# A change to a kernel

A Trainium2 kernel in raw Bass. Each change is traced through the code before it is run; then its result is given, and at the end why.

## The inputs

From the reference program:

~~~python
kernel_name = 'mk_seq_postln_d1_jaxref_r4_cc93b3'
_drawn_inputs = setup_inputs
def setup_inputs(seed: int=0):
    np.random.seed(seed)
    _w = jnp.asarray
    def _L0_attn_setup():
        import jax, jax.numpy as jnp
        import numpy as np
        FILTER_ORDER = 64
        def _pos_embedding(seq_len, dim):
            position = jnp.arange(seq_len, dtype=jnp.float32)[:, None]
            div_term = jnp.exp(jnp.arange(0, dim, 2, dtype=jnp.float32) * (-jnp.log(10000.0) / dim))
            ang = position * div_term
            pe = jnp.zeros((seq_len, dim), dtype=jnp.float32)
            pe = pe.at[:, 0::2].set(jnp.sin(ang))
            pe = pe.at[:, 1::2].set(jnp.cos(ang))
            return pe
        key = jax.random.key(seed)
        k1, k2, k3 = jax.random.split(key, 3)
        B, L, D = (4, 1024, 256)
        x = jax.random.normal(k1, (B, L, D), dtype=jnp.float32)
        W1 = jax.random.normal(k2, (FILTER_ORDER, D), dtype=jnp.float32) * (1.0 / np.sqrt(FILTER_ORDER))
        b1 = jnp.zeros((D,), dtype=jnp.float32)
        W2 = jax.random.normal(k3, (D, D), dtype=jnp.float32) * (1.0 / np.sqrt(D))
        b2 = jnp.zeros((D,), dtype=jnp.float32)
        return {'x': x, 'W1': W1, 'b1': b1, 'W2': W2, 'b2': b2}
    _L0_attn_in = _L0_attn_setup()
    def _L0_ffn_setup():
        import jax, jax.numpy as jnp
        import numpy as np
        NUM_EXPERTS = 8
        TOP_K = 2
        CAPACITY_FACTOR = 1.25
        key = jax.random.key(seed)
        ks = jax.random.split(key, 5)
        B, S, D, H, E = (4, 512, 256, 512, NUM_EXPERTS)
        scale = 0.02
        return {'x': jax.random.normal(ks[0], (B, S, D), dtype=jnp.float32), 'gate_w': jax.random.normal(ks[1], (E, D), dtype=jnp.float32) * scale, 'gate_proj_w': jax.random.normal(ks[2], (E, H, D), dtype=jnp.float32) * scale, 'up_proj_w': jax.random.normal(ks[3], (E, H, D), dtype=jnp.float32) * scale, 'down_proj_w': jax.random.normal(ks[4], (E, D, H), dtype=jnp.float32) * scale}
    _L0_ffn_in = _L0_ffn_setup()
    _d = {'L0_attn_x': _L0_attn_in['x'], 'L0_attn_W1': _L0_attn_in['W1'], 'L0_attn_b1': _L0_attn_in['b1'], 'L0_attn_W2': _L0_attn_in['W2'], 'L0_attn_b2': _L0_attn_in['b2'], 'L0_ffn_gate_w': _L0_ffn_in['gate_w'], 'L0_ffn_gate_proj_w': _L0_ffn_in['gate_proj_w'], 'L0_ffn_up_proj_w': _L0_ffn_in['up_proj_w'], 'L0_ffn_down_proj_w': _L0_ffn_in['down_proj_w']}
    _x0 = _d['L0_attn_x']
    _d['L0_attn_x'] = jax.random.normal(jax.random.fold_in(jax.random.key(seed), 1), (2, 2048, 256), dtype=_x0.dtype)
    del _x0
    return _d
def setup_inputs(seed=0):
    import zlib
    import numpy as np
    out = dict(_drawn_inputs(seed))
    spreads = {'L0_attn_b1': (0.0, 0.1), 'L0_attn_b2': (0.0, 0.1)}
    factors = {'L0_ffn_gate_w': 4.017,
     'L0_ffn_gate_proj_w': 3.601,
     'L0_ffn_up_proj_w': 3.581,
     'L0_ffn_down_proj_w': 3.575}
    for name, (base, spread) in spreads.items():
        noise = np.random.default_rng([zlib.crc32(name.encode()), seed]).standard_normal(out[name].shape)
        drawn = base * np.exp(spread * noise) if base else spread * noise
        out[name] = jnp.asarray(drawn.astype(out[name].dtype))
    for name, factor in factors.items():
        out[name] = (out[name] * factor).astype(out[name].dtype)
    return out
~~~

## The kernel

This version passes the check below. Parts that the changes do not touch are left out, as marked.

~~~python
from contextlib import ExitStack
import numpy as np
import concourse.bass as bass
from concourse import mybir
P = 128
B, L, D = 2, 2048, 256
T = B * L
NI = T // P
NB = NI // B
FO = 64
N1, N2 = L // P, P
GD = P // N1
LG = 8
LOADS = D // GD // LG
FILLS = D // GD // 2
CH = 32
NCH = D // CH
E, H, K = 8, 512, 2
CAP = int(1.25 * T / E)
RT = CAP // P
HALF = CAP // 2
ROWS = E * CAP
YS = 8
ZR = 4
DC, HC = D // P, H // P
WPART = DC * H
WSCALE = 16.0
EPS = 1e-5
OUT_OF_RANGE = 32768.0
F32 = mybir.dt.float32
F16 = mybir.dt.float16
U32 = mybir.dt.uint32
ALU = mybir.AluOpType
ACT = mybir.ActivationFunctionType
X = mybir.AxisListType.X
def constants():
# ... lines 37 to 48 left out
    across = np.zeros((GD, N1, N1, 2, GD))
# ... lines 50 to 54 left out
    forward, inverse = np.zeros((N1, P, 3, P)), np.zeros((N1, P, 3, P))
# ... lines 56 to 67 left out
    back = np.zeros((4, N1, 2, 2, N1, 4, 2))
# ... lines 69 to 71 left out
            back[q, :, 1, h, :, q, h] = -np.sin(th).T
    c["back"] = back.reshape(P, 2 * P).astype(f)
    c["ident"] = np.eye(P, dtype=f)
    c["below"] = np.triu(np.ones((P, P)), 1).astype(f)
    rows = np.zeros((P, K * E * NB + E + E))
    mask = np.ones((K * E, NB))
    mask[:, 0] = 0
    rows[:, 0:K * E * NB] = mask.reshape(-1)
    rows[:, K * E * NB:K * E * NB + E] = np.arange(E) * CAP - 1
    rows[:, K * E * NB + E:] = E - np.arange(E)
    c["rows"] = rows.astype(f)
    return c
def build(nc, xT, W1, b1, W2, b2, gateT, experts, posT, across, forward, inverse, back, ident, below, rows, out):
    fil_dram = nc.dram_tensor("fil_dram", (D, L), F32, kind="Internal").ap()
    xg_dram = [nc.dram_tensor(f"xg{k}_dram", (ROWS, D), F32, kind="Internal").ap() for k in range(K)]
    y_dram = [nc.dram_tensor(f"y{k}_dram", (ROWS, D), F32, kind="Internal").ap() for k in range(K)]
    ctx = ExitStack()
    with ctx:
        def sem(name):
            return ctx.enter_context(nc.semaphore(name))
        def sb(stack, name, shape, dt=F32):
            return stack.enter_context(nc.sbuf_tensor(name, shape, dt))
        xn = sb(ctx, "xn", [P, NI, D])
        c_ident = sb(ctx, "c_ident", [P, P])
        c_below = sb(ctx, "c_below", [P, P])
        c_rows = sb(ctx, "c_rows", [P, K * E * NB + 2 * E])
        c_ones = sb(ctx, "c_ones", [P, P])
        c_gate = sb(ctx, "c_gate", [P, DC, E])
# ... lines 100 to 141 left out
        yg = [sb(moe, f"yg{s}", [P, D]) for s in range(YS)]
        run = ExitStack()
        wst = [sb(run, f"wst{s}", [P, WPART]) for s in range(2)]
        xg = [sb(run, f"xg{s}", [P, RT, D]) for s in range(2)]
        xth = [sb(run, f"xth{s}", [P, DC, CAP], F16) for s in range(2)]
        xtl = [sb(run, f"xtl{s}", [P, DC, CAP], F16) for s in range(2)]
        ah = [sb(run, f"ah{s}", [P, HC, CAP], F16) for s in range(2)]
        al = [sb(run, f"al{s}", [P, HC, CAP], F16) for s in range(2)]
        s32 = [sb(run, f"s32_{s}", [P, HALF]) for s in range(2)]
        a32 = [sb(run, f"a32_{s}", [P, HALF]) for s in range(2)]
        ysb = [sb(run, f"ysb{s}", [P, RT, D]) for s in range(2)]
        run.close()
        fin = [sb(moe, f"fin{u}", [P, YS, D]) for u in range(2)]
        moe.close()
        ps = ctx.enter_context(nc.psum_tensor("ps", [P, 8, 512], F32))
        in_filter, in_across, in_back, in_const = (sem(n) for n in ("in_filter", "in_across", "in_back", "in_const"))
        in_ring = [sem(f"in_ring{s}") for s in range(2)]
        in_mats = [sem(f"in_mats{s}") for s in range(4)]
        fil_stored = [sem(f"fil_stored{c}") for c in range(DC)]
        zero_stored = sem("zero_stored")
        put_done = [sem(f"put_done{k}") for k in range(K)]
        in_xg = [sem(f"in_xg{s}") for s in range(2)]
        in_w = [sem(f"in_w{s}") for s in range(2)]
        y_stored = [sem(f"y_stored{s}") for s in range(2)]
        in_yg = [sem(f"in_yg{s}") for s in range(YS)]
# ... lines 167 to 174 left out
        cols_turned, xts_done, logits_full, normed, gsum_full = (sem(n) for n in ("cols_turned", "xts_done", "logits_full", "normed", "gsum_full"))
        r_step, e_ready, e_done, tot_ready, base_full, idx_ready, gate_done = (sem(n) for n in (
            "r_step", "e_ready", "e_done", "tot_ready", "base_full", "idx_ready", "gate_done"))
        xt_full, xth_done, xtl_done = sem("xt_full"), sem("xth_done"), sem("xtl_done")
        wh_done, wl_done = sem("wh_done"), sem("wl_done")
        gu_full, s_done, a_done, ah_done, al_done = (sem(n) for n in ("gu_full", "s_done", "a_done", "ah_done", "al_done"))
        y_full, y_done = sem("y_full"), sem("y_done")
        yg_used = sem("yg_used")
        fin_step, fin_sq, fin_scale, fin_done = (sem(n) for n in ("fin_step", "fin_sq", "fin_scale", "fin_done"))
        XT_PER = (RT + 1) // 2
        Q_PER = 2 * HC
        TURNED = (4, 5, 7)
        TURNS_AT = {1: (0, 1), 3: (2,)}
        src_x = xT.rearrange("b (s g p) (n m) -> b s (p n) g m", s=LOADS, g=LG, n=N1)
        src_f = fil_dram.rearrange("(s g p) (n m) -> s (p n) g m", s=LOADS, g=LG, n=N1)
        xg_v = [t.rearrange("(n j p) d -> n p j d", j=RT, p=P) for t in xg_dram]
# ... lines 191 to 193 left out
        def x1_columns(t, j4, s):
            return t[:, :, bass.ds(8 * GD * j4 + s * 2 * GD, 2 * GD)].rearrange("p k (g d) -> p k g d", g=2)
        block = ctx.enter_context(nc.Block())
        @block.sync
        def _(sp):
            for dst, src in ((w1[:, :], W1), (bias[:, 0, :], b1), (pos[:, :], posT), (w2[:, :, :], W2), (bias[:, 1, :], b2)):
                sp.dma_start(dst, src).then_inc(in_filter, 16)
            sp.dma_start(c_across[:, :], across).then_inc(in_across, 16)
            def load_ring(m, l2, s, src):
                sp.wait_ge(x1_full, 4 * (LOADS * m + 2 * l2 + s) + 4)
                sp.dma_start(ring[s][:, :, :], src[2 * l2 + s]).then_inc(in_ring[s], 16)
            def load_mats(s, k, both=True):
                sp.dma_start(matf[s].rearrange("p m h c -> p (m h c)"), forward[k]).then_inc(in_mats[s], 16)
                if both:
                    sp.dma_start(mati[s].rearrange("p m c -> p (m c)"), inverse[k]).then_inc(in_mats[s], 16)
# ... lines 209 to 217 left out
            with sp.Fori(1, N1 // 4) as k4:
                for s in range(4):
                    sp.wait_ge(fwd_full, 4 * k4 + s - 3)
                    load_mats(s, 4 * k4 + s, both=False)
            for s in range(4):
                sp.wait_ge(fwd_full, N1 + s - 3)
                load_mats(s, s)
            for s in range(2):
                load_ring(2, 0, s, src_x[1])
            with sp.Fori(1, N1 // 4) as k4:
                for s in range(4):
                    sp.wait_ge(z_full, 4 * k4 + s - 3)
                    load_mats(s, 4 * k4 + s)
            for s in range(2):
                load_ring(2, 1, s, src_x[1])
            with sp.Fori(0, N1 // 4) as k4:
                for s in range(4):
                    sp.wait_ge(z_full, N1 + 4 * k4 + s - 3)
                    load_mats(s, 4 * k4 + s)
            def load_rows(s, k, e):
                n = k * E + e
                sp.wait_ge(xt_full, XT_PER * (n + 1))
                sp.dma_start(xg[s][:, :, :], xg_v[k][e]).then_inc(in_xg[s], 16)
            def load_weights(e, parity):
                for j in range(3):
                    s = (3 * parity + j) % 2
                    sp.wait_ge(wl_done, 3 * e + j + 1)
                    sp.dma_start(wst[s][:, :], experts[e, :, j * WPART:(j + 1) * WPART]).then_inc(in_w[s], 16)
            def store_y(s, k, e):
                n = k * E + e
                sp.wait_ge(y_done, 2 + RT * (n + 1))
                sp.dma_start(y_v[k][e], ysb[s][:, :, :]).then_inc(y_stored[s], 16)
            sp.wait_ge(gate_done, 1)
            load_weights(0, 0)
            sp.wait_ge(put_done[0], 16 * NI)
            load_rows(0, 0, 0)
            load_rows(1, 0, 1)
            load_rows(0, 0, 2)
            load_weights(1, 1)
            with sp.Fori(0, (E - 4) // 2) as e2:
                e = 2 * e2 + 1
                for s in (1, 0):
                    load_rows(s, 0, e + (1 - s) + 2)
                    load_weights(e + (1 - s) + 1, 1 - s)
                    store_y(1 - s, 0, e + (1 - s) - 1)
            load_rows(1, 0, E - 1)
            load_weights(E - 2, 0)
            store_y(0, 0, E - 4)
            sp.wait_ge(put_done[1], 16 * NI)
            load_rows(0, 1, 0)
            load_weights(E - 1, 1)
            store_y(1, 0, E - 3)
            load_rows(1, 1, 1)
            store_y(0, 0, E - 2)
            load_rows(0, 1, 2)
            store_y(1, 0, E - 1)
            with sp.Fori(0, (E - 4) // 2) as e2:
                e = 2 * e2 + 1
                for s in (1, 0):
                    load_rows(s, 1, e + (1 - s) + 2)
                    store_y(1 - s, 1, e + (1 - s) - 1)
            load_rows(1, 1, E - 1)
            for e in range(E - 4, E):
                store_y(e % 2, 1, e)
            for b in range(B):
                with sp.Fori(0, NB // 4) as g:
                    sp.wait_ge(fin_done, 2 * YS + b * NB + 4 * (g + 1))
                    sp.dma_start(out_v[b, :, bass.ds(4 * g, 4), :], xn[:, bass.ds(b * NB + 4 * g, 4), :]).then_inc(out_stored, 16)
            sp.wait_ge(out_stored, 16 * (NI // 4))
        @block.gpsimd
        def _(pool):
            nc.gpsimd.memset(zeros[:, :], 0.0).then_inc(zeros_set, 1)
            nc.gpsimd.memset(c_ones[:, :], 1.0).then_inc(zeros_set, 1)
            pool.wait_ge(zeros_set, 2)
            for k in range(K):
                with pool.Fori(0, ROWS // P // ZR) as n:
                    pool.wait_ge(fwd_full, k * N1 + n + 4)
                    pool.dma_start(xg_zero[k][n], zeros[:, :]).then_inc(zero_stored, 16)
            pool.wait_ge(zero_stored, 16 * K * (ROWS // P // ZR))
            for b in range(B):
                pool.wait_ge(normed, NB * (b + 1))
                pool.wait_ge(idx_ready, b + 1)
                for k in range(K):
                    for i in range(b * NB, (b + 1) * NB):
                        nc.gpsimd.indirect_dma_start(
                            xg_dram[k][:, :], bass.IndirectOffsetOnAxis(ap=idx_put[:, k, i:i + 1], axis=0), xn[:, i, :], None,
                            bounds_check=ROWS - 1, oob_is_err=False).then_inc(put_done[k], 16)
            pool.sem_inc(yg_used, YS)
            for k in range(K):
                for s in range(2):
                    pool.wait_ge(y_stored[s], 16 * (E // 2) * (k + 1) + 16)
                for i in range(NI):
                    pool.wait_ge(yg_used, k * NI + i + 1)
                    nc.gpsimd.indirect_dma_start(
                        yg[i % YS][:, :], None, y_dram[k][:, :],
                        bass.IndirectOffsetOnAxis(ap=idx_get[:, k, i:i + 1], axis=0)).then_inc(in_yg[i % YS], 16)
        @block.scalar
        def _(act):
# ... lines 316 to 327 left out
            for n in range(DC * 4):
# ... lines 329 to 331 left out
                if n % 4 == 3:
                    act.wait_ge(f_done, n + 1)
                    act.wait_ge(tap_done, n // 4 + 1)
                    act.dma_start(fil_dram[(n // 4) * P:(n // 4 + 1) * P, :], fT[:, n // 4, :]).then_inc(fil_stored[n // 4], 16)
            act.dma_start(c_back[:, :, :], back.rearrange("p (h m) -> p h m", h=2)).then_inc(in_back, 16)
            for dst, src in ((c_ident[:, :], ident), (c_below[:, :], below), (c_rows[:, :], rows), (c_gate[:, :, :], gateT)):
                act.dma_start(dst, src).then_inc(in_const, 16)
            def keep_x1(m, buf):
                with act.Fori(0, FILLS // 4) as j4:
                    for s in range(4):
                        act.wait_ge(x1_full, 8 + FILLS * m + 4 * j4 + s + 1)
                        nc.scalar.activation(x1_columns(buf[0], j4, s), ps[:, s, :].rearrange("p (g k d) -> p k g d", g=2, d=GD),
                                             ACT.Copy).then_inc(x1h_done, 1)
            zv = z.rearrange("p c k -> p k c")
            def keep_z(b, k, s):
                act.wait_ge(z_full, b * N1 + k + 1)
                nc.scalar.activation(zv[:, bass.ds(2 * k, 2), :], ps[:, 4 + s, :].rearrange("p (r c) -> p r c", r=2),
                                     ACT.Copy).then_inc(z_done, 1)
            def keep_back(b):
                with act.Fori(0, NCH // 2) as c2:
                    for s in range(2):
                        act.wait_ge(back_full, NCH * b + 2 * c2 + s + 1)
                        nc.scalar.activation(xn[:, b * NB:(b + 1) * NB, bass.ds((2 * c2 + s) * CH, CH)],
                                             ps[:, 6 + s, :].rearrange("p (d i) -> p i d", i=NB), ACT.Copy).then_inc(back_kept, 1)
            def keep_turned(b):
                for q in range(NB // 2):
                    n = b * (NB // 2) + q
                    act.wait_ge(cols_turned, n + 1)
                    if n >= 3:
                        act.wait_ge(logits_full, n - 2)
                    nc.scalar.activation(xts[q % 3][:, :, :, :].rearrange("p t c r -> p (t c r)"), ps[:, TURNED[q % 3], :], ACT.Copy).then_inc(xts_done, 1)
            def normalise(lo, hi):
                for i in range(lo, hi):
                    nc.scalar.activation(xn[:, i, :], xn[:, i, :], ACT.Identity, bias=lnt[:, 7, i:i + 1], scale=lnt[:, 6, i:i + 1]).then_inc(normed, 1)
            def deviation(b):
                act.wait_ge(ln_step, 9 * b + 6)
                nc.scalar.activation(lnt[:, 5, b * NB:(b + 1) * NB], lnt[:, 3, b * NB:(b + 1) * NB], ACT.Sqrt).then_inc(sq_done, 1)
            def exps(b):
                act.wait_ge(e_ready, b + 1)
                act.wait_ge(cols_turned, NB // 2 * (b + 1))
                nc.scalar.activation(rt[:, 2, :], rt[:, 1, :], ACT.Exp).then_inc(e_done, 1)
# ... lines 373 to 398 left out
            deviation(1)
            exps(1)
            normalise(NB, 2 * NB)
            def turn_hi(n, s, j):
                w = 2 if 2 * j + 1 < RT else 1
                act.wait_ge(xt_full, 2 * XT_PER + XT_PER * n + j + 1)
                nc.scalar.activation(
                    xth[s][:, :, 2 * j * P:(2 * j + w) * P].rearrange("p c (t r) -> p t c r", t=w),
                    ps[:, 4 + j % 2, 0:w * D].rearrange("p (t c r) -> p t c r", t=w, c=DC), ACT.Copy).then_inc(xth_done, 1)
            def weights_hi(e, parity, j):
                s = (3 * parity + j) % 2
                act.wait_ge(in_w[s], 24 * (e - parity) + 16 * ((3 * parity + j) // 2 + 1))
                nc.scalar.activation(wh[:, bass.ds(e, 1), j * WPART:(j + 1) * WPART],
                                     wst[s][:, :].unsqueeze(1), ACT.Copy, scale=WSCALE).then_inc(wh_done, 1)
            def a_hi(n, s, j):
                act.wait_ge(a_done, 2 + Q_PER * n + j + 1)
                nc.scalar.activation(ah[s][:, j // 2, (j % 2) * HALF:(j % 2 + 1) * HALF], a32[j % 2][:, :],
                                     ACT.Copy).then_inc(ah_done, 1)
            def keep_y(n, s, t):
                if t == 0:
                    act.wait_ge(y_stored[s], 8 * (n - s) + 16)
                act.wait_ge(y_full, RT * n + t + 1)
                nc.scalar.activation(ysb[s][:, t, :], ps[:, 6 + (RT * s + t) % 2, 0:D], ACT.Copy, scale=1.0 / WSCALE).then_inc(y_done, 1)
            def expert(n, s, split=False, turn=True, last_rows=True):
                for j in range(Q_PER):
                    act.wait_ge(gu_full, Q_PER * n + j + 1)
                    act.wait_ge(a_done, Q_PER * n + j + 1)
                    nc.scalar.activation(s32[j % 2][:, :], ps[:, 2 * (j % 2), 0:HALF], ACT.Silu, scale=1.0 / WSCALE).then_inc(s_done, 1)
                    if j:
                        a_hi(n, s, j - 1)
                    if turn and j in TURNS_AT:
                        for t in TURNS_AT[j]:
                            turn_hi(n + 1, 1 - s, t)
                    if last_rows and 2 <= j < 2 + RT:
                        keep_y(n - 1, 1 - s, j - 2)
                    if split and j in (2, 4, 6):
                        weights_hi(n + 1, 1 - s, j // 2 - 1)
                a_hi(n, s, Q_PER - 1)
            for j in range(3):
                weights_hi(0, 0, j)
            for j in range(XT_PER):
                turn_hi(0, 0, j)
            expert(0, 0, split=True, last_rows=False)
            with act.Fori(0, (E - 2) // 2) as n2:
# ... lines 443 to 465 left out
        @block.tensor
        def _(pe):
            pe.sem_inc(x1_full, 8)
            pe.sem_inc(xt_full, 2 * XT_PER)
            mm = nc.tensor.matmul
            pe.wait_ge(in_filter, 80)
            for n in range(DC * 4):
# ... lines 473 to 476 left out
            for n in range(DC * 4):
# ... lines 478 to 480 left out
                for c in range(DC):
                    last = mm(ps[:, 4 + n % 4, :], w2[:, c, (n // 4) * P:(n // 4 + 1) * P],
                              hT[:, c, (n % 4) * 512:(n % 4 + 1) * 512], start=(c == 0), stop=(c == DC - 1))
                last.then_inc(f_full, 1)
            def go_across(m):
                with pe.Fori(0, LOADS // 2) as l2:
                    for s in range(2):
                        pe.wait_ge(in_ring[s], 16 * (LOADS // 2 * m + l2 + 1))
                        for j in range(4):
                            pe.wait_ge(x1_done, FILLS * m + 8 * l2 + 4 * s + j + 1)
                            for g in range(2):
                                last = mm(ps[:, j, g * 256:(g + 1) * 256], ring[s][:, 2 * j + g, :], c_across[:, :],
                                          start=True, stop=True)
                            last.then_inc(x1_full, 1)
# ... lines 495 to 500 left out
                def product(o, terms):
                    for n, (j, xhi, xlo) in enumerate(terms):
                        whi, wlo = matf[ms][:, j, 0, :], matf[ms][:, j, 1, :]
                        mm(o, whi, xhi, start=(n == 0), stop=False)
                        mm(o, whi, xlo, start=False, stop=False)
                        last = mm(o, wlo, xhi, start=False, stop=(n == 1))
                    return last
                product(ps[:, s, 0:D], ((0, reh, rel), (2, imh, iml)))
                product(ps[:, s, D:2 * D], ((1, reh, rel), (0, imh, iml))).then_inc(fwd_full, 1)
            def forward_x(b, k, s, ms):
                pe.wait_ge(prod_done, 2 * (N1 * b + k) + 2)
                forward(1 + b, k, x1b, s, ms)
# ... lines 513 to 521 left out
            def go_back(b):
                with pe.Fori(0, NCH // 2) as c2:
                    for s in range(2):
                        pe.wait_ge(zt_done, NCH * b + 2 * c2 + s + 1)
                        pe.wait_ge(back_kept, NCH * b + 2 * c2 + s + 1)
                        zs = zt[s].rearrange("p (d h i) -> p h d i", h=2, i=NB)
                        for h in range(2):
                            last = mm(ps[:, 6 + s, :], c_back[:, h, :], zs[:, h], start=(h == 0), stop=(h == 1))
                        last.then_inc(back_full, 1)
            def logits(b):
                pe.wait_ge(back_kept, 2 + NCH * (b + 1))
                for q in range(NB // 2 + 2):
                    n = b * (NB // 2) + q
                    if q < NB // 2:
                        if n >= 3:
                            pe.wait_ge(xts_done, n - 2)
                        for s in range(2):
                            for c in range(DC):
                                o = s * D + c * P
                                last = nc.tensor.transpose(ps[:, TURNED[q % 3], o:o + P], xn[:, b * NB + 2 * q + s, c * P:(c + 1) * P], c_ident[:, :])
                        last.then_inc(cols_turned, 1)
                    if q >= 2:
                        pe.wait_ge(xts_done, n - 1)
                        for s in range(2):
                            i = 2 * (q - 2) + s
                            for c in range(DC):
                                last = mm(ps[:, 6, i * E:(i + 1) * E], xts[(q - 2) % 3][:, s, c, :], c_gate[:, c, :],
                                          start=(c == 0), stop=(c == DC - 1), skip_group_check=True)
                        last.then_inc(logits_full, 1)
            def ranks_base(b):
                pe.wait_ge(tot_ready, b + 1)
                last = mm(ps[:, 6, 2 * P:2 * P + K * E], c_below[:, :], tot[:, b, :], start=True, stop=(b == 0), skip_group_check=True)
                if b:
                    last = mm(ps[:, 6, 2 * P:2 * P + K * E], c_ones[:, :], tot[:, 0, :], start=False, stop=True, skip_group_check=True)
                last.then_inc(base_full, 1)
# ... lines 557 to 566 left out
            for b in range(B):
# ... lines 568 to 580 left out
                go_back(b)
                if b == 0:
                    go_across(2)
                    pe.wait_ge(in_const, 64)
                    pe.wait_ge(zeros_set, 2)
                    logits(0)
                    for c in range(DC):
                        last = mm(ps[:, 6, 3 * P:3 * P + E], c_ones[:, :], c_gate[:, c, :], start=(c == 0), stop=(c == DC - 1), skip_group_check=True)
                    last.then_inc(gsum_full, 1)
                else:
                    logits(1)
                    ranks_base(1)
            def turn(n, s, j):
                if j == 0:
                    pe.wait_ge(in_xg[s], 8 * (n - s) + 16)
                if j == 2:
                    pe.wait_ge(xtl_done, XT_PER * n + 1)
                for t in range(2 * j, min(2 * j + 2, RT)):
                    for c in range(DC):
                        o = (t % 2) * D + c * P
                        last = nc.tensor.transpose(ps[:, 4 + j % 2, o:o + P], xg[s][:, t, c * P:(c + 1) * P], c_ident[:, :])
                last.then_inc(xt_full, 1)
            def split_mm(o, whi, wlo, xhi, xlo, start, stop):
                mm(o, whi, xhi, start=start, stop=False)
                mm(o, whi, xlo, start=False, stop=False)
                return mm(o, wlo, xhi, start=False, stop=stop)
            def wslice(w, e, off, width):
                return w[:, bass.ds(e, 1), off:off + width].rearrange("p a c -> p (a c)")
            def down(n, e, s, t):
                pe.wait_ge(y_done, RT * n + t + 1)
                if t == 0:
                    pe.wait_ge(al_done, 2 + Q_PER * (n + 1))
                    pe.wait_ge(wl_done, 2 + 3 * (e + 1))
                for c in range(HC):
                    off = 2 * WPART + c * D
                    last = split_mm(ps[:, 6 + (RT * s + t) % 2, 0:D], ah[s][:, c, t * P:(t + 1) * P], al[s][:, c, t * P:(t + 1) * P],
                                    wslice(wh, e, off, D), wslice(wl, e, off, D), c == 0, c == HC - 1)
                last.then_inc(y_full, 1)
            def expert(n, e, s, turn_next=True, last_rows=True, last_e=None):
                pe.wait_ge(xtl_done, XT_PER * (n + 1))
                pe.wait_ge(wl_done, 2 + 3 * e + 2)
                for j in range(Q_PER):
                    pe.wait_ge(a_done, Q_PER * n + j + 1)
                    r = slice((j % 2) * HALF, (j % 2 + 1) * HALF)
                    for part in range(2):
                        for c in range(DC):
                            off = part * WPART + c * H + (j // 2) * P
                            last = split_mm(ps[:, 2 * (j % 2) + part, 0:HALF], wslice(wh, e, off, P), wslice(wl, e, off, P),
                                            xth[s][:, c, r], xtl[s][:, c, r], c == 0, c == DC - 1)
                    last.then_inc(gu_full, 1)
                    if turn_next:
                        for t in TURNS_AT.get(j + 1, ()):
                            turn(n + 1, 1 - s, t)
                    if last_rows and 1 <= j < 1 + RT:
                        down(n - 1, e - 1 if last_e is None else last_e, 1 - s, j - 1)
            for j in range(XT_PER):
                turn(0, 0, j)
            expert(0, 0, 0, last_rows=False)
            with pe.Fori(0, (E - 2) // 2) as e2:
                e = 2 * e2 + 1
# ... lines 641 to 652 left out
        def _(dve):
# ... lines 654 to 660 left out
            def keep_x1(m, buf):
                with dve.Fori(0, FILLS // 4) as j4:
                    for s in range(4):
                        dve.wait_ge(x1h_done, FILLS * m + 4 * j4 + s + 1)
                        v.tensor_tensor(x1_columns(buf[1], j4, s), ps[:, s, :].rearrange("p (g k d) -> p k g d", g=2, d=GD),
                                        x1_columns(buf[0], j4, s), ALU.subtract).then_inc(x1_done, 1)
            def multiply(b, k, s):
                n = N1 * b + k
                dve.wait_ge(fwd_full, N1 + n + 1)
                dve.wait_ge(y_ready, 2 * n + 2)
                xs = ps[:, s, :].rearrange("p (r d) -> p r d", r=2)
                fs = fhat[:, bass.ds(k, 1), :, :].rearrange("p a r d -> p (a r) d")
                v.tensor_tensor(prod[s][:, 0], xs, fs, ALU.mult).then_inc(prod_done, 1)
                v.tensor_tensor(prod[s][:, 1], xs[:, ::-1, :], fs, ALU.mult).then_inc(prod_done, 1)
                dve.wait_ge(prod_done, 2 * n + 6)
                dve.wait_ge(z_done, n + 3)
                for w, op in ((0, ALU.subtract), (1, ALU.add)):
                    v.tensor_tensor(yhat[s][:, w, :], prod[s][:, w, 0], prod[s][:, w, 1], op).then_inc(y_ready, 1)
            def turn_back(b):
                dve.wait_ge(z_done, 4 + N1 * (b + 1))
                for c in range(NCH):
                    n = NCH * b + c
                    if n >= 2:
                        dve.wait_ge(back_full, n - 1)
                    v.transpose(zt[c % 2][:, :], z[:, c * CH:(c + 1) * CH, :].rearrange("p c k -> p (c k)")).then_inc(zt_done, 1)
# ... lines 686 to 696 left out
            def moments(b):
                lo, hi = b * NB, (b + 1) * NB
                dve.wait_ge(back_kept, 2 + NCH * (b + 1))
                with dve.Fori(lo, hi) as i:
                    v.bn_stats(stats[:, bass.ds(i, 1), :].rearrange("p a c -> p (a c)"),
                               xn[:, bass.ds(i, 1), :].rearrange("p a c -> p (a c)")).then_inc(st_done, 1)
                dve.wait_ge(st_done, hi)
                for n, step in enumerate(norm_steps(stats[:, lo:hi], lo, hi)):
                    if n:
                        dve.wait_ge(ln_step, 9 * b + n)
                    step().then_inc(ln_step, 1)
                dve.wait_ge(sq_done, b + 1)
                v.reciprocal(lnt[:, 6, lo:hi], lnt[:, 5, lo:hi]).then_inc(ln_step, 1)
                dve.wait_ge(ln_step, 9 * b + 8)
                v.scalar_tensor_tensor(lnt[:, 7, lo:hi], lnt[:, 4, lo:hi], -1.0, lnt[:, 6, lo:hi], ALU.mult, ALU.mult).then_inc(ln_step, 1)
            count = [0]
            def step(ins):
                ins.then_inc(r_step, 1)
                count[0] += 1
                dve.wait_ge(r_step, count[0])
            def ie(k):
                return rt[:, k, :].rearrange("p (i e) -> p i e", e=E)
            def over_e(ap):
                return ap.unsqueeze(2).to_broadcast([P, NB, E])
            def flat(t):
                return t.rearrange("p k e i -> p (k e i)")
            KEI = K * E * NB
# ... lines 724 to 746 left out
            def count_up(b):
                step(v.tensor_tensor_scan(flat(scan), c_rows[:, 0:KEI], flat(oh), 0.0, ALU.mult, ALU.add))
                v.tensor_copy(tot[:, b, :], scan[:, :, :, NB - 1].rearrange("p k e -> p (k e)")).then_inc(tot_ready, 1)
                step(v.tensor_tensor(rk[:, :], region, oh[:, :], ALU.mult))
                step(v.tensor_reduce(red[:, 1], rk[:, :].rearrange("p k e i -> p k i e"), X, ALU.add))
            def place(b):
                dve.wait_ge(base_full, b + 1)
                step(v.tensor_tensor(rk[:, :], scan[:, :], ps[:, 6, 2 * P:2 * P + K * E].rearrange("p (k e) -> p k e", k=K).unsqueeze(3).to_broadcast([P, K, E, NB]), ALU.add))
                step(v.tensor_tensor(rk[:, :], rk[:, :], oh[:, :], ALU.mult))
                step(v.tensor_reduce(red[:, 0], rk[:, :].rearrange("p k e i -> p k i e"), X, ALU.add))
                step(v.tensor_scalar(red[:, 2], red[:, 0], float(CAP), OUT_OF_RANGE, ALU.is_gt, ALU.mult))
                step(v.tensor_tensor(red[:, 3], red[:, 0], red[:, 1], ALU.add))
                v.tensor_tensor(idx_put[:, :, b * NB:(b + 1) * NB], red[:, 3], red[:, 2], ALU.add).then_inc(idx_ready, 1)
            def weigh(b):
                mine = slice(b * NB, (b + 1) * NB)
                step(v.tensor_scalar(red[:, 5], red[:, 0], float(CAP), None, ALU.is_le))
                step(v.tensor_tensor(idx_get[:, :, mine], red[:, 3], red[:, 5], ALU.mult))
                step(v.tensor_reduce(small[:, 1, :], ie(2), X, ALU.add))
                step(v.reciprocal(small[:, 2, :], small[:, 1, :]))
                step(v.tensor_tensor(red[:, 4], small[:, 3:5, :], small[:, 2, :].unsqueeze(1).to_broadcast([P, K, NB]), ALU.mult))
                step(v.tensor_tensor(small[:, 6, :], red[:, 4, 0], red[:, 4, 1], ALU.add))
                step(v.tensor_scalar(small[:, 6, :], small[:, 6, :], 1e-9, None, ALU.add))
                step(v.reciprocal(small[:, 7, :], small[:, 6, :]))
                step(v.tensor_tensor(w_top[:, :, mine], red[:, 4], small[:, 7, :].unsqueeze(1).to_broadcast([P, K, NB]), ALU.mult))
                step(v.tensor_tensor(w_top[:, :, mine], w_top[:, :, mine], red[:, 5], ALU.mult))
# ... lines 772 to 780 left out
            turn_back(0)
            keep_x1(2, x1b)
            moments(0)
            dve.wait_ge(in_const, 64)
            for k in range(12):
                multiply(1, k, k % 2)
                if k == 0:
# ... lines 788 to 806 left out
            weigh(1)
            dve.wait_ge(zero_stored, 16 * K * (ROWS // P // ZR))
            dve.sem_inc(gate_done, 1)
            def turn_lo(n, s, j):
                w = 2 if 2 * j + 1 < RT else 1
                dve.wait_ge(xth_done, XT_PER * n + j + 1)
                cols = lambda t: t[:, :, 2 * j * P:(2 * j + w) * P].rearrange("p c (t r) -> p t c r", t=w)
                v.tensor_tensor(cols(xtl[s]), ps[:, 4 + j % 2, 0:w * D].rearrange("p (t c r) -> p t c r", t=w, c=DC),
                                cols(xth[s]), ALU.subtract).then_inc(xtl_done, 1)
            def weights_lo(e, parity, j):
                s = (3 * parity + j) % 2
                dve.wait_ge(wh_done, 3 * e + j + 1)
                part = lambda t: t[:, bass.ds(e, 1), j * WPART:(j + 1) * WPART].rearrange("p a c -> p (a c)")
                v.scalar_tensor_tensor(part(wl), wst[s][:, :], WSCALE, part(wh), ALU.mult, ALU.subtract).then_inc(wl_done, 1)
            def a_lo(n, s, j):
                dve.wait_ge(ah_done, Q_PER * n + j + 1)
                r = slice((j % 2) * HALF, (j % 2 + 1) * HALF)
                v.tensor_tensor(al[s][:, j // 2, r], a32[j % 2][:, :], ah[s][:, j // 2, r], ALU.subtract).then_inc(al_done, 1)
            def expert(n, s, split=False, turn=True):
                for j in range(Q_PER):
                    dve.wait_ge(s_done, Q_PER * n + j + 1)
                    dve.wait_ge(al_done, Q_PER * n + j + 1)
                    v.scalar_tensor_tensor(a32[j % 2][:, :], ps[:, 2 * (j % 2) + 1, 0:HALF], 1.0 / WSCALE, s32[j % 2][:, :],
                                           ALU.mult, ALU.mult).then_inc(a_done, 1)
                    if j:
                        a_lo(n, s, j - 1)
                    if turn and j in TURNS_AT:
                        for t in TURNS_AT[j]:
                            turn_lo(n + 1, 1 - s, t)
                    if split and j in (3, 5, 7):
                        weights_lo(n + 1, 1 - s, (j - 3) // 2)
                a_lo(n, s, Q_PER - 1)
            def add_choice(k, i, round8, j, to=None):
                dve.wait_ge(in_yg[j], 16 * (k * (NI // YS) + round8 + 1))
                col = xn[:, bass.ds(i, 1), :].rearrange("p a c -> p (a c)")
                v.scalar_tensor_tensor(col if to is None else to, yg[j][:, :], w_top[:, k, bass.ds(i, 1)], col, ALU.mult, ALU.add).then_inc(yg_used, 1)
            def add_four(g, parity):
                for j in range(4):
                    add_choice(0, 8 * g + 4 * parity + j, g, 4 * parity + j)
            for j in range(3):
                weights_lo(0, 0, j)
            for j in range(XT_PER):
                turn_lo(0, 0, j)
            expert(0, 0, split=True)
            with dve.Fori(0, (E - 2) // 2) as e2:
# ... lines 852 to 886 left out
def kernel(L0_attn_x, L0_attn_W1, L0_attn_b1, L0_attn_W2, L0_attn_b2, L0_ffn_gate_w, L0_ffn_gate_proj_w,
# ... lines 888 to 906 left out
    aps = {k: nc.dram_tensor(f"in_{k}", v.shape, mybir.dt.from_np(v.dtype), kind="ExternalInput").ap() for k, v in arrays.items()}
    out = nc.dram_tensor("out_y", (T, D), F32, kind="ExternalOutput").ap()
    build(nc, out=out, **aps)
# ... lines 910 to 912 left out
~~~

## The check

Each version is built for the chip and then run in the instruction-level simulator with its race detector on. The run must end, and the outputs must be finite and agree with the reference within bounds. A version can fail by a data race, a semaphore race, a deadlock, NaN or inf, wrong values, a read of memory that it has not written, or a refusal by the build. The simulator fills memory that was never written with NaN and refuses most reads of bytes that still belong to an earlier tile. The race detector takes semaphore waits and drains, with what follows from them, as order. Queue order serves between TensorE's matmuls and transposes, except in the row-tile case below; on another engine it does not order a compute instruction's write after an earlier compute instruction's read, whatever the distance. It also counts as data races, when nothing orders them, two engines on one PSUM bank and 32-partition quadrant, reads included; two matmuls from different row tiles of one tiling mode into one bank and quadrant; and two Pool instructions in which different Q7 cores both read or both write the same 16 partitions, the cores being counted from each operand's start partition. A wait on an engine's compute instruction covers its earlier compute instructions. Most reads of SBUF or PSUM bytes last written under another tensor's name are refused, padding included.

## Change 1, to the kernel above

~~~diff
--- before.py
+++ after.py
@@ -72,6 +72,7 @@
             back[q, :, 1, h, :, q, h] = -np.sin(th).T
     c["back"] = back.reshape(P, 2 * P).astype(f)
     c["ident"] = np.eye(P, dtype=f)
+    c["ident16"] = np.eye(P, dtype=np.float16)
     c["below"] = np.triu(np.ones((P, P)), 1).astype(f)
     rows = np.zeros((P, K * E * NB + E + E))
     mask = np.ones((K * E, NB))
@@ -81,7 +82,7 @@
     rows[:, K * E * NB + E:] = E - np.arange(E)
     c["rows"] = rows.astype(f)
     return c
-def build(nc, xT, W1, b1, W2, b2, gateT, experts, posT, across, forward, inverse, back, ident, below, rows, out):
+def build(nc, xT, W1, b1, W2, b2, gateT, experts, posT, across, forward, inverse, back, ident, ident16, below, rows, out):
     fil_dram = nc.dram_tensor("fil_dram", (D, L), F32, kind="Internal").ap()
     xg_dram = [nc.dram_tensor(f"xg{k}_dram", (ROWS, D), F32, kind="Internal").ap() for k in range(K)]
     y_dram = [nc.dram_tensor(f"y{k}_dram", (ROWS, D), F32, kind="Internal").ap() for k in range(K)]
@@ -93,6 +94,7 @@
             return stack.enter_context(nc.sbuf_tensor(name, shape, dt))
         xn = sb(ctx, "xn", [P, NI, D])
         c_ident = sb(ctx, "c_ident", [P, P])
+        c_ident16 = sb(ctx, "c_ident16", [P, P], F16)
         c_below = sb(ctx, "c_below", [P, P])
         c_rows = sb(ctx, "c_rows", [P, K * E * NB + 2 * E])
         c_ones = sb(ctx, "c_ones", [P, P])
@@ -142,7 +144,8 @@
         yg = [sb(moe, f"yg{s}", [P, D]) for s in range(YS)]
         run = ExitStack()
         wst = [sb(run, f"wst{s}", [P, WPART]) for s in range(2)]
-        xg = [sb(run, f"xg{s}", [P, RT, D]) for s in range(2)]
+        xg = sb(run, "xg", [P, RT, D])
+        xgh, xgl = sb(run, "xgh", [P, RT, D], F16), sb(run, "xgl", [P, RT, D], F16)
         xth = [sb(run, f"xth{s}", [P, DC, CAP], F16) for s in range(2)]
         xtl = [sb(run, f"xtl{s}", [P, DC, CAP], F16) for s in range(2)]
         ah = [sb(run, f"ah{s}", [P, HC, CAP], F16) for s in range(2)]
@@ -153,6 +156,9 @@
         run.close()
         fin = [sb(moe, f"fin{u}", [P, YS, D]) for u in range(2)]
         moe.close()
+        halves = ExitStack()
+        ps16 = halves.enter_context(nc.psum_tensor("ps16", [P, 8, 1024], F16))
+        halves.close()
         ps = ctx.enter_context(nc.psum_tensor("ps", [P, 8, 512], F32))
         in_filter, in_across, in_back, in_const = (sem(n) for n in ("in_filter", "in_across", "in_back", "in_const"))
         in_ring = [sem(f"in_ring{s}") for s in range(2)]
@@ -160,7 +166,7 @@
         fil_stored = [sem(f"fil_stored{c}") for c in range(DC)]
         zero_stored = sem("zero_stored")
         put_done = [sem(f"put_done{k}") for k in range(K)]
-        in_xg = [sem(f"in_xg{s}") for s in range(2)]
+        in_xg = sem("in_xg")
         in_w = [sem(f"in_w{s}") for s in range(2)]
         y_stored = [sem(f"y_stored{s}") for s in range(2)]
         in_yg = [sem(f"in_yg{s}") for s in range(YS)]
@@ -175,16 +181,18 @@
         cols_turned, xts_done, logits_full, normed, gsum_full = (sem(n) for n in ("cols_turned", "xts_done", "logits_full", "normed", "gsum_full"))
         r_step, e_ready, e_done, tot_ready, base_full, idx_ready, gate_done = (sem(n) for n in (
             "r_step", "e_ready", "e_done", "tot_ready", "base_full", "idx_ready", "gate_done"))
+        rows_hi, rows_lo = sem("rows_hi"), sem("rows_lo")
         xt_full, xth_done, xtl_done = sem("xt_full"), sem("xth_done"), sem("xtl_done")
         wh_done, wl_done = sem("wh_done"), sem("wl_done")
         gu_full, s_done, a_done, ah_done, al_done = (sem(n) for n in ("gu_full", "s_done", "a_done", "ah_done", "al_done"))
         y_full, y_done = sem("y_full"), sem("y_done")
         yg_used = sem("yg_used")
         fin_step, fin_sq, fin_scale, fin_done = (sem(n) for n in ("fin_step", "fin_sq", "fin_scale", "fin_done"))
-        XT_PER = (RT + 1) // 2
+        XT_PER = 3
+        RW = RT - 1
         Q_PER = 2 * HC
         TURNED = (4, 5, 7)
-        TURNS_AT = {1: (0, 1), 3: (2,)}
+        TURNS_AT = {3: (0, 1), 5: (2,)}
         src_x = xT.rearrange("b (s g p) (n m) -> b s (p n) g m", s=LOADS, g=LG, n=N1)
         src_f = fil_dram.rearrange("(s g p) (n m) -> s (p n) g m", s=LOADS, g=LG, n=N1)
         xg_v = [t.rearrange("(n j p) d -> n p j d", j=RT, p=P) for t in xg_dram]
@@ -234,10 +242,11 @@
                 for s in range(4):
                     sp.wait_ge(z_full, N1 + 4 * k4 + s - 3)
                     load_mats(s, 4 * k4 + s)
-            def load_rows(s, k, e):
+            def load_rows(k, e):
                 n = k * E + e
-                sp.wait_ge(xt_full, XT_PER * (n + 1))
-                sp.dma_start(xg[s][:, :, :], xg_v[k][e]).then_inc(in_xg[s], 16)
+                if not (isinstance(n, int) and n == 0):
+                    sp.wait_ge(rows_lo, n)
+                sp.dma_start(xg[:, :, :], xg_v[k][e]).then_inc(in_xg, 16)
             def load_weights(e, parity):
                 for j in range(3):
                     s = (3 * parity + j) % 2
@@ -250,33 +259,33 @@
             sp.wait_ge(gate_done, 1)
             load_weights(0, 0)
             sp.wait_ge(put_done[0], 16 * NI)
-            load_rows(0, 0, 0)
-            load_rows(1, 0, 1)
-            load_rows(0, 0, 2)
+            load_rows(0, 0)
+            load_rows(0, 1)
+            load_rows(0, 2)
             load_weights(1, 1)
             with sp.Fori(0, (E - 4) // 2) as e2:
                 e = 2 * e2 + 1
                 for s in (1, 0):
-                    load_rows(s, 0, e + (1 - s) + 2)
+                    load_rows(0, e + (1 - s) + 2)
                     load_weights(e + (1 - s) + 1, 1 - s)
                     store_y(1 - s, 0, e + (1 - s) - 1)
-            load_rows(1, 0, E - 1)
+            load_rows(0, E - 1)
             load_weights(E - 2, 0)
             store_y(0, 0, E - 4)
             sp.wait_ge(put_done[1], 16 * NI)
-            load_rows(0, 1, 0)
+            load_rows(1, 0)
             load_weights(E - 1, 1)
             store_y(1, 0, E - 3)
-            load_rows(1, 1, 1)
+            load_rows(1, 1)
             store_y(0, 0, E - 2)
-            load_rows(0, 1, 2)
+            load_rows(1, 2)
             store_y(1, 0, E - 1)
             with sp.Fori(0, (E - 4) // 2) as e2:
                 e = 2 * e2 + 1
                 for s in (1, 0):
-                    load_rows(s, 1, e + (1 - s) + 2)
+                    load_rows(1, e + (1 - s) + 2)
                     store_y(1 - s, 1, e + (1 - s) - 1)
-            load_rows(1, 1, E - 1)
+            load_rows(1, E - 1)
             for e in range(E - 4, E):
                 store_y(e % 2, 1, e)
             for b in range(B):
@@ -334,7 +343,7 @@
                     act.wait_ge(tap_done, n // 4 + 1)
                     act.dma_start(fil_dram[(n // 4) * P:(n // 4 + 1) * P, :], fT[:, n // 4, :]).then_inc(fil_stored[n // 4], 16)
             act.dma_start(c_back[:, :, :], back.rearrange("p (h m) -> p h m", h=2)).then_inc(in_back, 16)
-            for dst, src in ((c_ident[:, :], ident), (c_below[:, :], below), (c_rows[:, :], rows), (c_gate[:, :, :], gateT)):
+            for dst, src in ((c_ident[:, :], ident), (c_ident16[:, :], ident16), (c_below[:, :], below), (c_rows[:, :], rows), (c_gate[:, :, :], gateT)):
                 act.dma_start(dst, src).then_inc(in_const, 16)
             def keep_x1(m, buf):
                 with act.Fori(0, FILLS // 4) as j4:
@@ -399,12 +408,19 @@
             deviation(1)
             exps(1)
             normalise(NB, 2 * NB)
+            def split_hi(n):
+                act.wait_ge(in_xg, 16 * (n + 1))
+                act.wait_ge(xt_full, XT_PER * (n + 1))
+                nc.scalar.activation(xgh[:, :, :], xg[:, :, :], ACT.Copy).then_inc(rows_hi, 1)
             def turn_hi(n, s, j):
-                w = 2 if 2 * j + 1 < RT else 1
-                act.wait_ge(xt_full, 2 * XT_PER + XT_PER * n + j + 1)
-                nc.scalar.activation(
-                    xth[s][:, :, 2 * j * P:(2 * j + w) * P].rearrange("p c (t r) -> p t c r", t=w),
-                    ps[:, 4 + j % 2, 0:w * D].rearrange("p (t c r) -> p t c r", t=w, c=DC), ACT.Copy).then_inc(xth_done, 1)
+                if j == 1:
+                    return
+                act.wait_ge(xt_full, XT_PER * (n + 1) + j + 1)
+                if j == 0:
+                    nc.scalar.activation(xth[s][:, :, 0:RW * P].rearrange("p c (t r) -> p t c r", t=RW),
+                                         ps16[:, 4, 0:RW * D].rearrange("p (t c r) -> p t c r", t=RW, c=DC), ACT.Copy).then_inc(xth_done, 1)
+                else:
+                    nc.scalar.activation(xth[s][:, :, RW * P:], ps16[:, 4, 0:D].rearrange("p (c r) -> p c r", c=DC), ACT.Copy).then_inc(xth_done, 1)
             def weights_hi(e, parity, j):
                 s = (3 * parity + j) % 2
                 act.wait_ge(in_w[s], 24 * (e - parity) + 16 * ((3 * parity + j) // 2 + 1))
@@ -424,6 +440,8 @@
                     act.wait_ge(gu_full, Q_PER * n + j + 1)
                     act.wait_ge(a_done, Q_PER * n + j + 1)
                     nc.scalar.activation(s32[j % 2][:, :], ps[:, 2 * (j % 2), 0:HALF], ACT.Silu, scale=1.0 / WSCALE).then_inc(s_done, 1)
+                    if turn and j == 0:
+                        split_hi(n + 1)
                     if j:
                         a_hi(n, s, j - 1)
                     if turn and j in TURNS_AT:
@@ -436,6 +454,7 @@
                 a_hi(n, s, Q_PER - 1)
             for j in range(3):
                 weights_hi(0, 0, j)
+            split_hi(0)
             for j in range(XT_PER):
                 turn_hi(0, 0, j)
             expert(0, 0, split=True, last_rows=False)
@@ -466,7 +485,7 @@
         @block.tensor
         def _(pe):
             pe.sem_inc(x1_full, 8)
-            pe.sem_inc(xt_full, 2 * XT_PER)
+            pe.sem_inc(xt_full, XT_PER)
             mm = nc.tensor.matmul
             pe.wait_ge(in_filter, 80)
             for n in range(DC * 4):
@@ -581,7 +600,7 @@
                 go_back(b)
                 if b == 0:
                     go_across(2)
-                    pe.wait_ge(in_const, 64)
+                    pe.wait_ge(in_const, 80)
                     pe.wait_ge(zeros_set, 2)
                     logits(0)
                     for c in range(DC):
@@ -590,15 +609,17 @@
                 else:
                     logits(1)
                     ranks_base(1)
-            def turn(n, s, j):
+            def turn(n, j):
                 if j == 0:
-                    pe.wait_ge(in_xg[s], 8 * (n - s) + 16)
-                if j == 2:
-                    pe.wait_ge(xtl_done, XT_PER * n + 1)
-                for t in range(2 * j, min(2 * j + 2, RT)):
+                    pe.wait_ge(rows_hi, n + 1)
+                elif j == 1:
+                    pe.wait_ge(rows_lo, n + 1)
+                else:
+                    pe.wait_ge(xth_done, 2 * n + 1)
+                for m, (x, t) in enumerate([((xgh, xgl)[j], t) for t in range(RW)] if j < 2 else [(xgh, RW), (xgl, RW)]):
                     for c in range(DC):
-                        o = (t % 2) * D + c * P
-                        last = nc.tensor.transpose(ps[:, 4 + j % 2, o:o + P], xg[s][:, t, c * P:(c + 1) * P], c_ident[:, :])
+                        o = m * D + c * P
+                        last = nc.tensor.transpose(ps16[:, 4 + j % 2, o:o + P], x[:, t, c * P:(c + 1) * P], c_ident16[:, :])
                 last.then_inc(xt_full, 1)
             def split_mm(o, whi, wlo, xhi, xlo, start, stop):
                 mm(o, whi, xhi, start=start, stop=False)
@@ -617,7 +638,8 @@
                                     wslice(wh, e, off, D), wslice(wl, e, off, D), c == 0, c == HC - 1)
                 last.then_inc(y_full, 1)
             def expert(n, e, s, turn_next=True, last_rows=True, last_e=None):
-                pe.wait_ge(xtl_done, XT_PER * (n + 1))
+                pe.wait_ge(xth_done, 2 * (n + 1))
+                pe.wait_ge(xtl_done, 2 * (n + 1))
                 pe.wait_ge(wl_done, 2 + 3 * e + 2)
                 for j in range(Q_PER):
                     pe.wait_ge(a_done, Q_PER * n + j + 1)
@@ -630,11 +652,11 @@
                     last.then_inc(gu_full, 1)
                     if turn_next:
                         for t in TURNS_AT.get(j + 1, ()):
-                            turn(n + 1, 1 - s, t)
+                            turn(n + 1, t)
                     if last_rows and 1 <= j < 1 + RT:
                         down(n - 1, e - 1 if last_e is None else last_e, 1 - s, j - 1)
             for j in range(XT_PER):
-                turn(0, 0, j)
+                turn(0, j)
             expert(0, 0, 0, last_rows=False)
             with pe.Fori(0, (E - 2) // 2) as e2:
                 e = 2 * e2 + 1
@@ -781,7 +803,7 @@
             turn_back(0)
             keep_x1(2, x1b)
             moments(0)
-            dve.wait_ge(in_const, 64)
+            dve.wait_ge(in_const, 80)
             for k in range(12):
                 multiply(1, k, k % 2)
                 if k == 0:
@@ -807,12 +829,18 @@
             weigh(1)
             dve.wait_ge(zero_stored, 16 * K * (ROWS // P // ZR))
             dve.sem_inc(gate_done, 1)
+            def split_lo(n):
+                dve.wait_ge(rows_hi, n + 1)
+                v.tensor_tensor(xgl[:, :, :], xg[:, :, :], xgh[:, :, :], ALU.subtract).then_inc(rows_lo, 1)
             def turn_lo(n, s, j):
-                w = 2 if 2 * j + 1 < RT else 1
-                dve.wait_ge(xth_done, XT_PER * n + j + 1)
-                cols = lambda t: t[:, :, 2 * j * P:(2 * j + w) * P].rearrange("p c (t r) -> p t c r", t=w)
-                v.tensor_tensor(cols(xtl[s]), ps[:, 4 + j % 2, 0:w * D].rearrange("p (t c r) -> p t c r", t=w, c=DC),
-                                cols(xth[s]), ALU.subtract).then_inc(xtl_done, 1)
+                if j == 0:
+                    return
+                dve.wait_ge(xt_full, XT_PER * (n + 1) + j + 1)
+                if j == 1:
+                    v.tensor_copy(xtl[s][:, :, 0:RW * P].rearrange("p c (t r) -> p t c r", t=RW),
+                                  ps16[:, 5, 0:RW * D].rearrange("p (t c r) -> p t c r", t=RW, c=DC)).then_inc(xtl_done, 1)
+                else:
+                    v.tensor_copy(xtl[s][:, :, RW * P:], ps16[:, 4, D:2 * D].rearrange("p (c r) -> p c r", c=DC)).then_inc(xtl_done, 1)
             def weights_lo(e, parity, j):
                 s = (3 * parity + j) % 2
                 dve.wait_ge(wh_done, 3 * e + j + 1)
@@ -828,6 +856,8 @@
                     dve.wait_ge(al_done, Q_PER * n + j + 1)
                     v.scalar_tensor_tensor(a32[j % 2][:, :], ps[:, 2 * (j % 2) + 1, 0:HALF], 1.0 / WSCALE, s32[j % 2][:, :],
                                            ALU.mult, ALU.mult).then_inc(a_done, 1)
+                    if turn and j == 0:
+                        split_lo(n + 1)
                     if j:
                         a_lo(n, s, j - 1)
                     if turn and j in TURNS_AT:
@@ -845,6 +875,7 @@
                     add_choice(0, 8 * g + 4 * parity + j, g, 4 * parity + j)
             for j in range(3):
                 weights_lo(0, 0, j)
+            split_lo(0)
             for j in range(XT_PER):
                 turn_lo(0, 0, j)
             expert(0, 0, split=True)
~~~

### Trace

1. The diff in order.
 - `c["ident16"]`, a `build` argument and SBUF `c_ident16` (256 B a partition).
 - `xg[2]` becomes one fp32 `xg` plus fp16 `xgh` and `xgl`.
 - `ps16` [P, 8, 1024] fp16 is opened and closed before `ps`, so both names lie on the same banks.
 - `in_xg` becomes one semaphore; `rows_hi` and `rows_lo` are new; XT_PER = 3, RW = 4, `TURNS_AT = {3: (0, 1), 5: (2,)}`.
 - `load_rows` waits on `rows_lo` instead of `xt_full`.
 - Five DMAs go on `in_const`, waits 64 to 80.
 - ACT: `split_hi` and a new `turn_hi`. PE: `xt_full` seed 3, a new `turn` into `ps16` banks 4 and 5, `expert` waits on `xth_done` and `xtl_done`.
 - DVE: `split_lo` and a new `turn_lo`.

2. Constants. CAP = int(1.25*4096/8) = 640, RT = 5, HALF = 320, Q_PER = 8. The old XT_PER was (5+1)//2 = 3, so the new 3 is the same number. `in_const`: 5 DMAs of 16 give 80, which both printed waits ask for.

3. Space and operands. Old `xg`: 2*5*256*4 = 10240 B. New: 5120 + 2560 + 2560 = 10240 B. Growth is the 256 B identity; the total cannot be formed because allocations are left out. The transposes read fp16 and write fp16 PSUM, which matches the rule that a transpose writes the input dtype. Turns 0 and 1 fill 4*256*2 = 2048 B, exactly one bank. ScalarE and VectorE may read fp16 from PSUM. `split_lo` subtracts SBUF operands into SBUF. All legal.

4. Does any read meet another tensor's name? Turn 0 writes all of `ps16` bank 4 and turn 1 all of bank 5. Turn 2 rewrites columns 0:512 of bank 4. Every read in `turn_hi` and `turn_lo` uses `ps16` over bytes just written under `ps16`. The printed expert matmuls use banks 0-3 and 6-7 under `ps`.

5. Single `xg`: can a load overwrite rows still read? Load n waits `rows_lo >= n`. `split_lo(n-1)` gives that count after waiting `rows_hi >= n`, which follows `split_hi(n-1)`, so both readers are done. `split_hi` waits `in_xg >= 16*(n+1)`; loads are serial through `rows_lo`, so increments from two loads never mix. For n = 0 the wait is skipped; `gate_done` and `put_done[0]` stand before it.

6. `xgh` and `xgl` reuse. `split_hi(n)` waits `xt_full >= 3(n+1)`. With seed 3 this means 3n turn increments, so turns of n-1 are complete. n = 0 passes on the seed; n = 1 asks 6, n = 15 asks 48. `split_lo(n)` inherits this through `rows_hi`. Sound.

7. Deadlock. In expert n PE issues turns 0 and 1 of n+1 after its j = 2 matmuls and turn 2 after j = 4. `split_hi(n+1)` and `split_lo(n+1)` run in ACT's and DVE's j = 0. Turn 2 waits `xth_done >= 2(n+1)+1`, given by `turn_hi` at ACT j = 3, whose `gu_full` PE gave before. Loads: load 3 needs `rows_lo >= 3`, from `split_lo(2)` in expert 1 at j = 0; load 3 is needed only in expert 2. SP's `load_weights(1,1)` sits behind load 2, which needs `split_lo(1)` in expert 0 at j = 0, before the first weights are needed at j = 2. No cycle in the printed lines; the loop bodies of the expert phase on ACT, PE and DVE are partly left out.

8. PE writes against readers of banks 4 and 5. `expert(n)` on PE starts with `xth_done >= 2(n+1)` and `xtl_done >= 2(n+1)`, so turns of n+1 come after every bank 4 and 5 read for n. Turn 2 rewrites bank 4 after `xth_done >= 2n+1`, the ACT read of turn 0. DVE may still read bank 5 then, a different bank. Sound.

9. Do two reading engines share a bank? For j = 0 only ACT reads bank 4; for j = 1 only DVE reads bank 5. For j = 2 ACT reads `ps16[:, 4, 0:D]` after `act.wait_ge(xt_full, XT_PER * (n + 1) + j + 1)`, and DVE reads `ps16[:, 4, D:2 * D]` after the same wait on `xt_full`. For n = 0 both wait for 6, for n = 1 both for 9. Both are bank 4, all 128 partitions, disjoint columns.

10. Is anything else ordering these two reads? In the old code `turn_lo` waited `xth_done`, so DVE read after ACT. The new `turn_lo` waits only `xt_full`. In the prologue ACT runs `turn_hi` 0 and 2, DVE `turn_lo` 1 and 2; DVE's turn 2 waits on no later ACT increment, and ACT's on no DVE one. In expert 0 at j = 5, DVE first runs `a_lo(n, s, 4)`, which waits `ah_done >= 5`; ACT gives that with `a_hi(4)`, issued before `turn_hi(…, 2)`, so it does not cover that read. In the other direction ACT at j = 5 waits `a_done` 6, with its offset of 2 a DVE product of j = 3, before DVE's turn 2. Nothing orders the pair either way.

11. The Trainium skill's PSUM page states that ScalarE-read with VectorE-read in one bank and quadrant collides even on disjoint columns. The check counts it, reads included. The release comes from one PE increment, so the reads also overlap in time, first at n = 0.

12. Weighing. Loads, splits, counts and names close. No printed line points to a build refusal. The unordered ACT and DVE reads of bank 4 at turn 2 occur for every expert from the prologue on. The forecast is a data race by PSUM bank conflict, first at turn 2 of n = 0.

Verdict before the run: it fails with a data race (chance of passing: 4 in 100).

### Result

The version failed with a data race.

~~~text
PsumBankConflict: PSUM bank conflict (core 0): Activation READ(ps16) and the earlier DVE READ(ps16) both use PSUM bank 4, partitions 0-31, and nothing orders them: the earlier instruction is DVE instruction #323 and engine Activation is only synchronized with DVE instructions through #321.
Prior Instruction I-6847 : DVE TensorCopy wait:S[xt_full]>=6 out=[dt.float16@xtl0_set+512:[[1280, 128], [640, 2], [1, 128]]] in=[dt.float16@ps16_set+4352:[[8192, 128], [1, 256]]]  update:S[xtl_done]++1
Current Instruction I-1502 : ACT Activation wait:S[xt_full]>=6 out=[dt.float16@xth0_set+512:[[1280, 128], [640, 2], [1, 128]]] in=[dt.float16@ps16_set+4096:[[8192, 128], [1, 256]], 0, 1, 0] func=ActivationFunctionType.Copy  update:S[xth_done]++1
~~~

## Trying a fix

Steps 9 and 10 found this: I-6847 (DVE, `ps16_set+4352`) and I-1502 (Activation, `ps16_set+4096`) read bank 4 with `xt_full>=6`, turn 2 of n = 0. The repair restores DVE's wait on `xth_done`, count `2 * (n + 1)`; moving banks would also need a new PE wait.

~~~diff
--- before.py
+++ after.py
@@ -841,4 +841,5 @@
                                   ps16[:, 5, 0:RW * D].rearrange("p (t c r) -> p t c r", t=RW, c=DC)).then_inc(xtl_done, 1)
                 else:
+                    dve.wait_ge(xth_done, 2 * (n + 1))
                     v.tensor_copy(xtl[s][:, :, RW * P:], ps16[:, 4, D:2 * D].rearrange("p (c r) -> p c r", c=DC)).then_inc(xtl_done, 1)
             def weights_lo(e, parity, j):
~~~

ACT gives two `xth_done` increments per n, so count 2(n+1) puts DVE's turn 2 read after ACT's. ACT's turn 2 itself waits only on PE, and no wait ahead of it in ACT's queue needs DVE's turn 2, so no cycle appears. The next turn 0 still waits for `xtl_done` through PE. What remains is a second fault, in left-out loop bodies or in the `ps16` names, which the early stop would have hidden; the printed waits on `rows_hi`, `rows_lo` and `in_xg` close. Chance of passing: 87 in 100.

The patched version passed the check.

The run confirms that with the `xth_done` wait before the last row block's copy the patched version passes; it was not run on a chip. This cures the fault: ACT's read of bank 4 completes before DVE's starts. It puts ACT's read first, where either order would do, and gives up the overlap of those two reads, which one bank and quadrant forbid anyway. The rest of the change is kept. The printed code shows no other place to mend.

## Why change 1 failed

The check counts as a data race two engines on one PSUM bank and quadrant with nothing to order them, reads included. The Trainium skill's PSUM page states that a ScalarE read and a VectorE read there collide when they overlap in time, even on disjoint columns. Before the change `dve.wait_ge(xth_done, XT_PER * n + j + 1)` in `turn_lo` protected these lines. By that page a chip would raise `PSUM_COLLISION` and could return wrong data when the reads overlap.

The trace in hindsight. The forecast was right, and steps 9 and 10 decided it. Step 11 infers too much: one PE increment releases both reads, but either engine may still be held by earlier work, so it does not follow that "the reads also overlap in time". The message shows only that nothing orders them.

Step 7 rested partly on left-out loop bodies. The patched version ran to its end with those bodies unchanged and with the counts of step 8 as they were, which settles that doubt for the simulator only.

To carry over. When a change lets two engines access one PSUM bank and 32-partition quadrant, reads included, check that waits order the two accesses, directly or through another engine, since disjoint columns do not separate them.
